# Two attention halves, each followed by top-2 routed experts

A Trainium2 kernel in raw Bass, and a series of changes to it. Each change is traced through the code, then its result is given.

The kernel runs `setup` once and then `project`, `attend`, `route`, `experts` and `combine` for each of two halves, with `finish` clearing the semaphores and joining the engines after every stage. Inside a stage each engine has its own instruction stream, built after `setup` mainly by `loop` from any straight-line steps, a rolled `Fori` and a straight-line tail; n is the item and s the build-time index that picks slots and guards. Most buffers have two slots, chosen by `s % 2`. A `Signal` starts at twice its unit, so `wait` asks for item n and `before` for item n - back, and a `Chain` orders dependent instructions on one engine. Most DMA transfers add 16 to per-slot semaphores, which the engines await before they read or refill a slot.

## The inputs

The reference program's inputs, by name, type and shape:

~~~text
L0_attn_a_x: float32 [16, 256, 128]
L0_attn_a_Wq: float32 [128, 128]
L0_attn_a_bq: float32 [128]
L0_attn_a_Wk: float32 [128, 128]
L0_attn_a_bk: float32 [128]
L0_attn_a_Wv: float32 [128, 128]
L0_attn_a_bv: float32 [128]
L0_attn_b_w_tor: float32 [128, 128]
L0_attn_b_b_tor: float32 [128]
L0_attn_b_in_proj_w: float32 [384, 128]
L0_attn_b_in_proj_b: float32 [384]
L0_attn_b_out_w: float32 [128, 128]
L0_attn_b_out_b: float32 [128]
L0_ffn_Wr: float32 [128, 8]
L0_ffn_Wg: float32 [8, 128, 512]
L0_ffn_Wu: float32 [8, 128, 512]
L0_ffn_Wd: float32 [8, 512, 128]
~~~

## The kernel

This version passes the check below. Parts that the changes do not touch are left out, as marked.

~~~python
from contextlib import ExitStack
import numpy as np
import concourse.bass as bass
from concourse import mybir
F32 = mybir.dt.float32
F32R = mybir.dt.float32r
BF16 = mybir.dt.bfloat16
I32 = mybir.dt.int32
U32 = mybir.dt.uint32
ALU = mybir.AluOpType
ACT = mybir.ActivationFunctionType
X = mybir.AxisListType.X
P = 128
ROWS, POSITIONS, D = 16, 256, 128
TOKENS = ROWS * POSITIONS
TILES = TOKENS // P
HEADS, HD = 16, 8
SCALE = 1.0 / float(np.sqrt(np.float32(HD)))
EPS = 1e-5
BATCH = 4
TB = BATCH * P
BATCHES = TILES // BATCH
SLOTS = 6
STACK = SLOTS * HD
EXPERTS, HIDDEN, TOPK = 8, 512, 2
CHUNKS = HIDDEN // P
DEPTH_SCALE = float(1.0 / np.sqrt(12))
REGION = TOKENS + P
STEPS = 72
SPARE = STEPS - TOPK * TOKENS // P
REGION_ROWS = EXPERTS * REGION + SPARE * P
PAIR = 2 * P
C_IDENT, C_UPPER, C_BIAS, C_MASK_A, C_MASK_B, C_EXPERT, C_BASE, C_STEP, C_ROOT, C_END = (int(x) for x in np.cumsum(
    [0, P, P, 32, 64, 64, EXPERTS, EXPERTS, STEPS, 1]))
def constants():
# ... lines 36 to 48 left out
    c[:, C_BASE:C_STEP] = np.arange(EXPERTS) * REGION
    c[:, C_STEP:C_ROOT] = np.arange(STEPS)
    c[:, C_ROOT] = -0.5
    return c
class Signal:
    def __init__(self, sem, per=1):
        self.sem, self.per = sem, per
    def start(self, eng):
        eng.sem_inc(self.sem, 2 * self.per)
    def wait(self, eng, n, part=None):
        eng.wait_ge(self.sem, n * self.per + (2 * self.per + (self.per if part is None else part)))
    def before(self, eng, n, back):
        eng.wait_ge(self.sem, n * self.per + (3 - back) * self.per)
class Chain:
    def __init__(self, sem, eng, per):
        self.sem, self.eng, self.per = sem, eng, per
        self.count = 0
    def item(self, n):
        self.n, self.count = n, 0
    def link(self, ins):
        ins.then_inc(self.sem, 1)
        self.count += 1
        self.eng.wait_ge(self.sem, self.n * self.per + self.count)
    def close(self):
        assert self.count == self.per, (self.count, self.per)
def settle(k, eng):
    eng.sem_inc(k.idle, 1)
def emptied(eng, sem, n, s, per):
    if s >= 2:
        eng.wait_ge(sem, (n - s % 2) * (per // 2))
def loop(eng, step, first, unroll, passes, end):
    for t in range(first):
        step(t, t)
    if passes:
        with eng.Fori(0, passes) as i:
            for v in range(unroll):
                step(i * unroll + (first + v), first + v)
    for t in range(first + unroll * passes, end):
        step(t, t)
class Kernel:
    pass
def allocate(nc, ctx):
    k = Kernel()
    k.nc = nc
    def sb(name, shape, dt=F32):
        return ctx.enter_context(nc.sbuf_tensor(name, shape, dt))
    k.idle = ctx.enter_context(nc.semaphore("idle"))
    k.used = []
    def sem(name):
        k.used.append(nc.alloc_semaphore(name))
        return k.used[-1]
    k.sem = sem
    k.bank = [ctx.enter_context(nc.psum_tensor(f"bank{i}", [P, 512], F32)) for i in range(8)]
# ... lines 102 to 106 left out
    k.zeros = sb("zeros", [P, D])
    k.table = sb("table", [1, STEPS, 2], I32)
    k.split = sb("split", [P, 5, 2, D], F32R)
    k.wv = [sb("wv_a", [P, D]), sb("wv_b", [P, D])]
# ... lines 111 to 122 left out
def setup(k, d):
# ... lines 124 to 126 left out
    with ExitStack() as ctx:
        stage = ctx.enter_context(nc.sbuf_tensor("stage", [P, 2, 2, HIDDEN], F32))
        raw = ctx.enter_context(nc.sbuf_tensor("raw", [P, 5, D], F32))
# ... lines 130 to 136 left out
        def _(sp):
            for dst, src in fixed:
                sp.dma_start(dst, src).then_inc(loaded, 16)
            for r in range(3):
                sp.dma_start(k.rows[:, r, :], d.rows[r:r + 1, :].to_broadcast([P, D])).then_inc(loaded, 16)
            for e in range(EXPERTS):
                if e >= 2:
                    sp.wait_ge(split_lo, e - 1)
                for j, w in enumerate((d.wg, d.wu)):
                    sp.dma_start(stage[:, e % 2, j, :], w[e, :, :]).then_inc(stage_sem[e % 2], 16)
            sp.wait_ge(staged, 1)
            for j in range(SPARE):
                sp.dma_start(d.routed[EXPERTS * REGION + j * P:EXPERTS * REGION + (j + 1) * P, :],
                             k.zeros[:, :]).then_inc(loaded, 16)
            sp.wait_ge(loaded, 16 * (len(fixed) + 3 + SPARE))
        @block.vector
        def _(dve):
            nc.vector.memset(k.ones[:, :], 1.0)
            nc.vector.memset(k.zeros[:, :], 0.0).then_inc(staged, 1)
            dve.wait_ge(loaded, 16 * (len(fixed) + 3))
            nc.vector.tensor_copy(k.upper[:, :], k.const[:, C_UPPER:C_BIAS])
            nc.vector.tensor_copy(k.split[:, :, 0, :], raw[:, :, :]).then_inc(staged, 1)
            dve.wait_ge(staged, 2)
            nc.vector.tensor_tensor(k.split[:, :, 1, :], raw[:, :, :], k.split[:, :, 0, :].bitcast(F32), ALU.subtract)
            for e in range(EXPERTS):
                dve.wait_ge(split_hi, e + 1)
                nc.vector.tensor_tensor(k.wgu[:, e, :, 1, :], stage[:, e % 2, :, :],
                                        k.wgu[:, e, :, 0, :].bitcast(F32), ALU.subtract).then_inc(split_lo, 1)
        @block.scalar
        def _(act):
            for e in range(EXPERTS):
                act.wait_ge(stage_sem[e % 2], 32 * (e // 2 + 1))
                nc.scalar.activation(k.wgu[:, e, :, 0, :], stage[:, e % 2, :, :], ACT.Copy).then_inc(split_hi, 1)
def normalise(k, chain, n, u, src, moments, rooted, ready, free=None):
    nc = k.nc
# ... lines 172 to 177 left out
    last.then_inc(moments.sem, 1)
    rooted.wait(chain.eng, n)
    if free:
        free()
# ... lines 182 to 192 left out
def project(k, d, half):
# ... lines 194 to 196 left out
    W = [2, 3, 4] if second else [None, 0, 1]
# ... lines 198 to 209 left out
    with ExitStack() as ctx:
        sb = lambda name, shape, dt=F32: ctx.enter_context(nc.sbuf_tensor(f"proj_{tag}_{name}", shape, dt))
# ... lines 212 to 224 left out
        def _(sp):
            def step(n, s):
                u = s % 2
                part2.wait(sp, n)
                at = bass.ds(n * TB, TB)
                for j, (slot, many) in enumerate(((0, 3), (3, 2), (5, 1))):
                    sp.dma_start(d.stack[0, :, slot:slot + many, at],
                                 parts[u][:, j:j + 1, 0, :].to_broadcast([P, many, TB])).then_inc(stored[u], 16)
                    sp.dma_start(d.stack[1, :, slot:slot + many, at], parts[u][:, 0:many, 1, :]).then_inc(stored[u], 16)
                v_out.wait(sp, n)
                sp.dma_start(d.v[at, :].rearrange("(t p) c -> p t c", p=P), v[u][:, :, :]).then_inc(stored[u], 16)
            loop(sp, step, 0, 2, BATCHES // 2, BATCHES)
            for u in range(2):
                sp.wait_ge(stored[u], 16 * stores * BATCHES // 2)
        @block.vector
        def _(dve):
# ... lines 241 to 243 left out
            def step(n, s):
                u = s % 2
                chain.item(n)
                normalise(k, chain, n, u, k.stream, moments, rooted, normed, lambda: turned.before(dve, n, 2))
                chain.close()
                copied.wait(dve, n)
                q_ready.before(dve, n, 2)
                k_ready.before(dve, n, 2)
                nc.vector.tensor_copy(hi[u][:, :], k.xT[u][:, :]).then_inc(high.sem, 1)
                if second:
                    torus.wait(dve, n)
                    torus_copied.wait(dve, n)
                    low.wait(dve, n)
                    nc.vector.tensor_copy(hi[u][:, :], xt[u][:, :]).then_inc(torus_high.sem, 1)
                q_ready.wait(dve, n)
                rest1.before(dve, n, 2)
                part0.before(dve, n, 1)
                nc.vector.tensor_scalar(qk[u][:, 0, :], psq[:, :], k.cols[:, W[1]:W[1] + 1], SCALE,
                                        ALU.add, ALU.mult).then_inc(q_out.sem, 1)
                k_out.wait(dve, n)
                q_out.wait(dve, n)
                emptied(dve, stored[u], n, s, 16 * stores)
                nc.vector.tensor_copy(parts[u][:, 0, :, :], qk[u][:, :, :]).then_inc(part0.sem, 1)
            loop(dve, step, 2, 2, BATCHES // 2 - 1, BATCHES)
        @block.scalar
        def _(act):
            for x in (copied, torus_copied, k_out, v_out, part1):
                x.start(act)
            def step(n, s):
                u = s % 2
                turned.wait(act, n)
                low.before(act, n, 2)
                v_ready.before(act, n, 2)
                nc.scalar.activation(k.xT[u][:, :], psT[u][:, :], ACT.Copy).then_inc(copied.sem, 1)
                if second:
                    torus.wait(act, n)
                    torus_low.before(act, n, 2)
                    nc.scalar.activation(xt[u][:, :], pst[:, :], ACT.Identity, bias=k.cols[:, W[0]:W[0] + 1])\
                        .then_inc(torus_copied.sem, 1)
                k_ready.wait(act, n)
                part0.before(act, n, 2)
                rest1.before(act, n, 2)
                nc.scalar.activation(qk[u][:, 1, :], psk[:, :], ACT.Identity, bias=k.cols[:, W[2]:W[2] + 1])\
                    .then_inc(k_out.sem, 1)
                v_ready.wait(act, n)
                emptied(act, stored[u], n, s, 16 * stores)
                nc.scalar.activation(v[u][:, :, :].rearrange("p t c -> p (t c)"), psv[:, :], ACT.Copy).then_inc(v_out.sem, 1)
                rest1.wait(act, n)
                nc.scalar.activation(parts[u][:, 1, :, :], qk[u][:, :, :], ACT.Copy).then_inc(part1.sem, 1)
            loop(act, step, 2, 2, BATCHES // 2 - 1, BATCHES)
        @block.gpsimd
        def _(pool):
            for x in (rooted, low, torus_low, rest1, part2):
                x.start(pool)
            def step(n, s):
                u = s % 2
                root_of_variance(k, pool, n, u, moments, rooted)
                high.wait(pool, n)
                q_ready.before(pool, n, 2)
                k_ready.before(pool, n, 2)
                nc.gpsimd.tensor_tensor(lo[u][:, :], k.xT[u][:, :], hi[u][:, :].bitcast(F32), ALU.subtract).then_inc(low.sem, 1)
                if second:
                    torus_high.wait(pool, n)
                    nc.gpsimd.tensor_tensor(lo[u][:, :], xt[u][:, :], hi[u][:, :].bitcast(F32), ALU.subtract)\
                        .then_inc(torus_low.sem, 1)
                part0.wait(pool, n)
                nc.gpsimd.tensor_tensor(qk[u][:, :, :], qk[u][:, :, :], parts[u][:, 0, :, :], ALU.subtract).then_inc(rest1.sem, 1)
                part1.wait(pool, n)
                nc.gpsimd.tensor_tensor(parts[u][:, 2, :, :], qk[u][:, :, :], parts[u][:, 1, :, :], ALU.subtract).then_inc(part2.sem, 1)
            loop(pool, step, 0, 2, BATCHES // 2, BATCHES)
        @block.tensor
        def _(pe):
            for x in (turned, torus, q_ready, k_ready, v_ready):
                x.start(pe)
            def step(n, s):
                u = s % 2
                normed.wait(pe, n)
                copied.before(pe, n, 2)
                for t in range(BATCH):
                    last = nc.tensor.transpose(psT[u][:, t * P:(t + 1) * P], k.norm_x[u][:, t, :], k.ident)
                last.then_inc(turned.sem, 1)
                low.wait(pe, n)
                high.wait(pe, n)
                if second:
                    torus_copied.before(pe, n, 1)
                    three(pst, W[0], u).then_inc(torus.sem, 1)
                    torus_high.wait(pe, n)
                    torus_low.wait(pe, n)
                q_out.before(pe, n, 1)
                three(psq, W[1], u).then_inc(q_ready.sem, 1)
                k_out.before(pe, n, 1)
                three(psk, W[2], u).then_inc(k_ready.sem, 1)
                final_copied.wait(pe, n)
                v_out.before(pe, n, 1)
                for t in range(BATCH):
                    last = nc.tensor.matmul(psv[:, t * D:(t + 1) * D], xt[u][:, t * P:(t + 1) * P],
                                            k.wv[half][:, :], start=True, stop=True)
                last.then_inc(v_ready.sem, 1)
            loop(pe, step, 0, 2, BATCHES // 2, BATCHES)
def attend(k, d, half):
# ... lines 344 to 365 left out
    with ExitStack() as ctx:
        sb = lambda name, shape, dt=F32: ctx.enter_context(nc.sbuf_tensor(f"att_{tag}_{name}", shape, dt))
# ... lines 368 to 382 left out
        def _(sp):
            def step(m, s):
                v = s % 2
                if isinstance(m, int) and m < 2:
                    pass
                else:
                    sp.wait_ge(scored.sem, m * 2 + (2 * 1 - 2))
                    sp.wait_ge(values.sem, m * 2 + (2 * 1 - 2))
                at = bass.ds(m * PAIR, PAIR)
                for side, to in ((0, qs), (1, ks)):
                    for a in range(2):
                        src = d.stack[side, :, :, at].rearrange("(h a e) s t -> a (e s) h t", a=2, e=HD)
                        sp.dma_start(to[v][64 * a:64 * a + STACK, :, :], src[a]).then_inc(loaded[v], 16)
                for g in range(group):
                    src = d.v[at, :].rearrange("(b q) c -> q b c", q=blk)
                    sp.dma_start(vd[v][blk * g:blk * (g + 1), :, :], src).then_inc(loaded[v], 16)
            loop(sp, step, 2, 2, (TILES // 2 - 2) // 2, TILES // 2)
        def pair_loaded(eng, n, s):
            eng.wait_ge(loaded[s // 2 % 2], (n - s % 4) * (4 * loads) + 16 * loads)
        @block.gpsimd
        def _(pool):
# ... lines 404 to 411 left out
            def step(n, s):
# ... lines 413 to 421 left out
                if s >= 2 and s - 2 < TILES:
                    m, u = n - 2, s % 2
                    tile = k.stream[:, bass.ds(m, 1), :].rearrange("p a c -> p (a c)")
                    even.wait(pool, m)
                    if second:
                        back.before(pool, m, 2)
                        nc.gpsimd.tensor_tensor(mix[u][:, :], mix[u][:, :], k.rows[:, 1, :], ALU.add).then_inc(summed.sem, 1)
                        mapped_added.before(pool, m, 2)
                        settle(k, pool)
                        nc.gpsimd.tensor_tensor(base[u][:, :], tile, k.rows[:, 2, :], ALU.add).then_inc(based.sem, 1)
                    else:
                        chain.item(m)
                        settle(k, pool)
                        chain.link(nc.gpsimd.tensor_tensor(base[u][:, :], tile, k.rows[:, 0, :], ALU.add))
                        settle(k, pool)
                        nc.gpsimd.tensor_tensor(tile, mix[u][:, :], base[u][:, :], ALU.add).then_inc(summed.sem, 1)
            loop(pool, step, 4, 4, (TILES - 4) // 4, TILES + 2)
        @block.tensor
        def _(pe):
            for x in (scored, turned, mixed, back, mapped):
                x.start(pe)
            def score(n, s):
                pair_loaded(pe, n, s)
                shifted.before(pe, n, 2)
                settle(k, pe)
                u, v = s % 2, s // 2 % 2
                for h in range(rounds):
                    for a in range(2):
                        for b in range(nb):
                            at = slice((s % 2) * P + b * blk, (s % 2) * P + (b + 1) * blk)
                            rows = slice(64 * a, 64 * a + STACK)
                            last = nc.tensor.matmul(psS[u][a][b * blk:(b + 1) * blk, h * blk:(h + 1) * blk],
                                                    qs[v][rows, h, at], ks[v][rows, h, at], start=True, stop=True,
                                                    tile_position=(64 * a, b * blk))
                last.then_inc(scored.sem, 1)
            def mixing(n, s):
# ... lines 458 to 460 left out
                even.before(pe, n, 1)
                flat = lambda b, i: vx[u][:, b, :, :, :].rearrange("p a h e -> p (a h e)")[
                    :, i * group * (HD + 1):(i + 1) * group * (HD + 1)]
                for b in range(nb):
# ... lines 465 to 473 left out
                for i in range(turns):
                    last = nc.tensor.transpose(psP[i // 4][:, (i % 4) * P:(i % 4 + 1) * P],
                                               prob[u][:, i * group:(i + 1) * group, :].rearrange("p h c -> p (h c)"), k.ident)
                last.then_inc(turned.sem, 1)
            def turn_back(n, s):
                summed.wait(pe, n)
                back_copied.before(pe, n, 1)
                mapped_added.before(pe, n, 1)
                nc.tensor.transpose(psE[:, 0:P], mix[s % 2][:, :], k.ident).then_inc(back.sem, 1)
            def map_out(n, s):
                back_copied.wait(pe, n)
                nc.tensor.matmul(psE[:, P:2 * P], mixT[s % 2][:, :], k.wout[:, :], start=True, stop=True).then_inc(mapped.sem, 1)
            def step(n, s):
                if s < TILES:
                    score(n, s)
                if second and 3 <= s < TILES + 3:
                    turn_back(n - 3, s - 3)
                if 2 <= s < TILES + 2:
                    mixing(n - 2, s - 2)
                if 1 <= s < TILES + 1:
                    turn(n - 1, s - 1)
                if second and 3 <= s < TILES + 3:
                    map_out(n - 3, s - 3)
            loop(pe, step, 4, 4, (TILES - 4) // 4, TILES + 3)
        @block.vector
        def _(dve):
            for x in (shifted, even, mapped_added):
                x.start(dve)
            chain = Chain(chain_sem, dve, 3 if second else 2)
            bias = k.const[:, C_BIAS:C_MASK_A].unsqueeze(1).to_broadcast([P, rounds, blk]) if second else None
            def soften(n, s):
                u = s % 2
                chain.item(n)
                scored.wait(dve, n)
                if second:
                    turned.before(dve, n, 2)
                    for a in range(2):
# ... lines 511 to 540 left out
            def add_map(n, s):
                mapped.wait(dve, n)
                based.wait(dve, n)
                nc.vector.tensor_tensor(k.stream[:, bass.ds(n, 1), :].rearrange("p a c -> p (a c)"), psE[:, P:2 * P],
                                        base[s % 2][:, :], ALU.add).then_inc(mapped_added.sem, 1)
            def step(n, s):
                if s < TILES:
                    soften(n, s)
                if s >= TILES:
                    chain.item(n)
                if 2 <= s < TILES + 2:
                    divide(n - 2, s - 2)
                for _ in range(chain.per - chain.count):
                    dve.sem_inc(chain_sem, 1)
                if second and 3 <= s < TILES + 3:
                    add_map(n - 3, s - 3)
            loop(dve, step, 4, 4, (TILES - 4) // 4, TILES + 3)
        @block.scalar
        def _(act):
            for x in (risen, turned_copied, back_copied):
                x.start(act)
            def step(n, s):
                if s < TILES:
                    shifted.wait(act, n)
                    nc.scalar.activation(prob[s % 2][:, :, :], prob[s % 2][:, :, :], ACT.Exp).then_inc(risen.sem, 1)
                if second and 3 <= s < TILES + 3:
                    m, u = n - 3, (s - 3) % 2
                    back.wait(act, m)
                    nc.scalar.activation(mixT[u][:, :], psE[:, 0:P], ACT.Copy).then_inc(back_copied.sem, 1)
                if 1 <= s < TILES + 1:
                    m, u = n - 1, (s - 1) % 2
                    turned.wait(act, m)
                    mixed.before(act, m, 2)
                    half_turns = turns // 2
                    for j in range(2):
                        b, c = (j, 0) if turns == 8 else (0, j * half_turns * P)
                        nc.scalar.activation(probT[u][:, j * half_turns:(j + 1) * half_turns, :].rearrange("p i t -> p (i t)"),
                                             psP[b][:, c:c + half_turns * P], ACT.Copy).then_inc(turned_copied.sem, 1)
            loop(act, step, 4, 4, (TILES - 4) // 4, TILES + 3)
def route(k, d, layer):
    nc = k.nc
    tag = "ab"[layer]
    sem = lambda name, per=1: Signal(k.sem(f"route_{tag}_{name}"), per)
    normed, turned, copied, moments, rooted = sem("normed"), sem("turned"), sem("copied"), sem("moments"), sem("rooted", 2)
    logits, gap, risen, picked, ranked, placed, read = (sem(x) for x in ("logits", "gap", "risen", "picked", "ranked", "placed", "read"))
    sent = [k.sem(f"route_{tag}_sent{u}") for u in range(2)]
    kept = [k.sem(f"route_{tag}_kept{u}") for u in range(2)]
    chain_sem, table_sem, totals, tails, settled = (
        k.sem(f"route_{tag}_{x}") for x in ("chain", "table", "totals", "tails", "settled"))
    per_batch = TOPK * BATCH
    psT = [k.bank[0], k.bank[1]]
    psL, psR, psC = k.bank[2], k.bank[3], k.bank[4]
    with ExitStack() as ctx:
        sb = lambda name, shape, dt=F32: ctx.enter_context(nc.sbuf_tensor(f"route_{tag}_{name}", shape, dt))
# ... lines 595 to 623 left out
        def _(sp):
            def step(n, s):
                u = s % 2
                at = bass.ds(n * TB, TB)
                sp.dma_start(d.kept[at, :].rearrange("(t p) c -> p t c", p=P),
                             k.stream[:, bass.ds(n * BATCH, BATCH), :]).then_inc(kept[u], 16)
            loop(sp, step, 0, 2, BATCHES // 2, BATCHES)
            sp.wait_ge(table_sem, 1)
            for e in range(EXPERTS):
                end = sp.value_load(count_i[0:1, e:e + 1], min_val=0, max_val=TOKENS)
                sp.dma_start(d.routed[bass.ds(end + e * REGION, P), :], k.zeros[:, :]).then_inc(tails, 16)
            sp.wait_ge(settled, 1)
            sp.dma_start(d.route.rearrange("(t p) c -> p t c", p=P), records[:, :, 0:4]).then_inc(tails, 16)
            sp.wait_ge(tails, 16 * (EXPERTS + 1))
            for u in range(2):
                sp.wait_ge(kept[u], 16 * BATCHES // 2)
        @block.gpsimd
        def _(pool):
            rooted.start(pool)
            def step(n, s):
                u = s % 2
                root_of_variance(k, pool, n, u, moments, rooted)
                if isinstance(n, int) and n == 0:
                    return
                send(n - 1, s - 1)
            def send(n, s):
                u = s % 2
                placed.wait(pool, n)
                settle(k, pool)
                for t in range(BATCH):
                    for j in range(TOPK):
                        pool.indirect_dma_start(
                            d.routed[:, :], bass.IndirectOffsetOnAxis(ap=place[u][:, t, j:j + 1], axis=0),
                            k.norm_x[u][:, t, :], None).then_inc(sent[u], 16)
            loop(pool, step, 2, 2, (BATCHES - 2) // 2, BATCHES)
            send(BATCHES - 1, BATCHES - 1)
            for u in range(2):
                pool.wait_ge(sent[u], 16 * per_batch * BATCHES // 2)
        @block.tensor
        def _(pe):
            for x in (turned, logits, ranked):
                x.start(pe)
            def step(n, s):
                u = s % 2
                normed.wait(pe, n)
                copied.before(pe, n, 2)
                for t in range(BATCH):
                    last = nc.tensor.transpose(psT[u][:, t * P:(t + 1) * P], k.norm_x[u][:, t, :], k.ident)
                last.then_inc(turned.sem, 1)
                copied.wait(pe, n)
                read.before(pe, n, 1)
                for t in range(BATCH):
                    last = nc.tensor.matmul(psL[:, t * EXPERTS:(t + 1) * EXPERTS], k.xT[u][:, t * P:(t + 1) * P],
                                            k.wr[:, :], start=True, stop=True)
                last.then_inc(logits.sem, 1)
                picked.wait(pe, n)
                placed.before(pe, n, 1)
                for t in range(BATCH):
                    out = psR[:, t * EXPERTS:(t + 1) * EXPERTS]
                    nc.tensor.matmul(out, k.upper[:, :], both[u][:, t, :], start=True, stop=False)
                    for e in range(t):
                        nc.tensor.matmul(out, k.ones[:, :], both[u][:, e, :], start=False, stop=False)
                    last = nc.tensor.matmul(out, k.ones[:, :], seen[u][:, :], start=False, stop=True)
                last.then_inc(ranked.sem, 1)
            loop(pe, step, 0, 2, BATCHES // 2, BATCHES)
            placed.wait(pe, BATCHES - 1)
            nc.tensor.matmul(psC[:, 0:EXPERTS], k.ones[:, :], seen[BATCHES % 2][:, :], start=True, stop=True).then_inc(totals, 1)
        @block.scalar
        def _(act):
            for x in (copied, risen):
                x.start(act)
            def step(n, s):
                u = s % 2
                turned.wait(act, n)
                logits.before(act, n, 2)
                nc.scalar.activation(k.xT[u][:, :], psT[u][:, :], ACT.Copy).then_inc(copied.sem, 1)
                gap.wait(act, n)
                placed.before(act, n, 2)
                nc.scalar.activation(rise[u][:, :], less[u][:, :], ACT.Exp).then_inc(risen.sem, 1)
            loop(act, step, 0, 2, BATCHES // 2, BATCHES)
        @block.vector
        def _(dve):
            for x in (moments, normed, gap, read, picked, placed):
                x.start(dve)
            chain = Chain(chain_sem, dve, 12)
            nc.vector.memset(seen[0][:, :], 0.0)
            base = k.const[:, C_BASE:C_STEP]
            number = k.const[:, C_EXPERT:C_BASE]
            def step(n, s):
                u = s % 2
                chain.item(n)
                normalise(k, chain, n, u, k.stream, moments, rooted, normed,
                          lambda: emptied(dve, sent[u], n, s, 16 * per_batch))
                logits.wait(dve, n)
                ins = nc.vector.tensor_copy(logit[u][:, :, :], psL[:, 0:BATCH * EXPERTS].rearrange("p (t e) -> p t e", e=EXPERTS))
                ins.then_inc(read.sem, 1)
                read.wait(dve, n)
                settle(k, dve)
                for t in range(BATCH):
                    last = nc.vector.max(top[u][:, t, :], logit[u][:, t, :])
                chain.link(last)
                settle(k, dve)
                for t in range(BATCH):
                    last = nc.vector.max_index(index[u][:, t, :], top[u][:, t, :], logit[u][:, t, :])
# ... lines 728 to 748 left out
                    base.unsqueeze(1).to_broadcast([P, BATCH, EXPERTS]), ALU.add))
                chain.link(nc.vector.tensor_tensor(
                    spot[u][:, :, :, :], hot[u][:, :, :, :],
                    rank[u][:, :, :].unsqueeze(2).to_broadcast([P, BATCH, TOPK, EXPERTS]), ALU.mult))
                chain.link(nc.vector.tensor_reduce(record[u][:, :, 0:TOPK], spot[u][:, :, :, :], X, ALU.add))
                nc.vector.tensor_copy(records[:, bass.ds(n * BATCH, BATCH), :], record[u][:, :, :])
                last = nc.vector.tensor_copy(place[u][:, :, :], record[u][:, :, 0:TOPK])
                last.then_inc(placed.sem, 1)
                chain.close()
            loop(dve, step, 2, 2, BATCHES // 2 - 1, BATCHES)
            links = [0]
            def then(ins):
                ins.then_inc(table_sem, 1)
                links[0] += 1
                dve.wait_ge(table_sem, links[0])
            dve.wait_ge(totals, 1)
            then(nc.vector.tensor_copy(count_i[:, :], psC[:, 0:EXPERTS]))
            then(nc.vector.tensor_scalar(tiles_i[:, :], count_i[:, :], P - 1, None, ALU.add))
            then(nc.vector.tensor_scalar(tiles_i[:, :], tiles_i[:, :], 7, None, ALU.arith_shift_right))
# ... lines 768 to 770 left out
            steps = k.const[0:1, C_STEP:C_ROOT]
            wide = [1, STEPS, EXPERTS]
            then(nc.vector.tensor_tensor(past[:, :, :], steps.unsqueeze(2).to_broadcast(wide),
                                         upto[0:1, :].unsqueeze(1).to_broadcast(wide), ALU.is_ge))
# ... lines 775 to 793 left out
def experts(k, d, layer):
    nc = k.nc
    tag = "ab"[layer]
    sem = lambda name, per=1: Signal(k.sem(f"moe_{tag}_{name}"), per)
    turned, high, low, gated, upped, glowing, hidden = (sem(x) for x in ("turned", "high", "low", "gated", "upped", "glowing", "hidden"))
    crossed, crossed_copied, downed, out_ready = sem("crossed"), sem("crossed_copied"), sem("downed"), sem("out_ready")
    loaded = [k.sem(f"moe_{tag}_loaded{u}") for u in range(2)]
    stored = [k.sem(f"moe_{tag}_stored{u}") for u in range(2)]
    psG, psU = k.bank[0:2], k.bank[2:4]
    psH, psX, psY = k.bank[4], k.bank[5], k.bank[6]
    FIRST, PASSES = 3, (STEPS - 4) // 2
    with ExitStack() as ctx:
        sb = lambda name, shape, dt=F32: ctx.enter_context(nc.sbuf_tensor(f"moe_{tag}_{name}", shape, dt))
        rows = [sb(f"rows{u}", [P, D]) for u in range(2)]
        hi = [sb(f"hi{u}", [P, P], F32R) for u in range(2)]
        lo = [sb(f"lo{u}", [P, P], F32R) for u in range(2)]
        glow = [sb(f"glow{u}", [P, HIDDEN]) for u in range(2)]
        hid = [sb(f"hid{u}", [P, HIDDEN]) for u in range(2)]
        hidT = [sb(f"hidT{u}", [P, HIDDEN]) for u in range(2)]
        out = [sb(f"out{u}", [P, D]) for u in range(2)]
        block = ctx.enter_context(nc.Block())
        @block.sync
        def _(sp):
            def step(n, s):
                u = s % 2
                row = sp.value_load(k.table[0:1, bass.ds(n, 1), 0:1].rearrange("p a c -> p (a c)"), min_val=0, max_val=REGION_ROWS - P)
                if s >= 2:
                    turned.before(sp, n, 2)
                sp.dma_start(rows[u][:, :], d.routed[bass.ds(row, P), :]).then_inc(loaded[u], 16)
            loop(sp, step, FIRST, 2, PASSES, STEPS)
        @block.gpsimd
        def _(pool):
            def step(n, s):
                u = s % 2
                out_ready.wait(pool, n)
                settle(k, pool)
                pool.dma_start(d.expert[bass.ds(n * P, P), :], out[u][:, :]).then_inc(stored[u], 16)
            loop(pool, step, FIRST, 2, PASSES, STEPS)
            for u in range(2):
                pool.wait_ge(stored[u], 16 * STEPS // 2)
        @block.tensor
        def _(pe):
# ... lines 836 to 871 left out
            def step(n, s):
                if s < STEPS:
                    up(n, s)
                if s >= 1:
                    down(n - 1, s - 1)
                if s + 1 < STEPS:
                    turn(n + 1, s + 1)
                if s < STEPS:
                    cross(n, s)
            loop(pe, step, FIRST, 2, PASSES, STEPS + 1)
        @block.scalar
        def _(act):
            for x in (high, glowing, crossed_copied):
                x.start(act)
            def halve(n, s):
                u = s % 2
                turned.wait(act, n)
                upped.before(act, n, 2)
                nc.scalar.activation(hi[u][:, :], psX[:, 0:P], ACT.Copy).then_inc(high.sem, 1)
            halve(0, 0)
            def step(n, s):
                u = s % 2
                gated.wait(act, n)
                hidden.before(act, n, 2)
                nc.scalar.activation(glow[u][:, :], psG[u][:, :], ACT.Silu).then_inc(glowing.sem, 1)
                if s + 1 < STEPS:
                    halve(n + 1, s + 1)
                crossed.wait(act, n)
                downed.before(act, n, 2)
                nc.scalar.activation(hidT[u][:, :], psH[:, :], ACT.Copy).then_inc(crossed_copied.sem, 1)
            loop(act, step, FIRST, 2, PASSES, STEPS)
        @block.vector
        def _(dve):
            for x in (low, hidden, out_ready):
                x.start(dve)
            def halve(n, s):
                u = s % 2
                high.wait(dve, n)
                upped.before(dve, n, 2)
                nc.vector.tensor_tensor(lo[u][:, :], psX[:, 0:P], hi[u][:, :].bitcast(F32), ALU.subtract).then_inc(low.sem, 1)
            def give(n, s):
                u = s % 2
                downed.wait(dve, n)
                emptied(dve, stored[u], n, s, 16)
                nc.vector.tensor_copy(out[u][:, :], psY[:, 0:D]).then_inc(out_ready.sem, 1)
            halve(0, 0)
            def step(n, s):
                u = s % 2
                if s < STEPS:
                    upped.wait(dve, n)
                    glowing.wait(dve, n)
                    crossed.before(dve, n, 2)
                    nc.vector.tensor_tensor(hid[u][:, :], psU[u][:, :], glow[u][:, :], ALU.mult).then_inc(hidden.sem, 1)
                if s + 1 < STEPS:
                    halve(n + 1, s + 1)
                if s >= 1:
                    give(n - 1, s - 1)
            loop(dve, step, FIRST, 2, PASSES, STEPS + 1)
def combine(k, d, layer):
    nc = k.nc
    tag = "ab"[layer]
    last_layer = layer == 1
    sem = lambda name, per=1: Signal(k.sem(f"join_{tag}_{name}"), per)
    placed, first, joined = sem("placed"), sem("first"), sem("joined")
    loaded = [k.sem(f"join_{tag}_loaded{u}") for u in range(4)]
    fetched = [k.sem(f"join_{tag}_fetched{u}") for u in range(4)]
    stored = [k.sem(f"join_{tag}_stored{u}") for u in range(4)]
    by_position = lambda ap, n: ap.rearrange("(s b) c -> b s c", s=ROWS)[bass.ds(n * (P // ROWS), P // ROWS), :, :]
    with ExitStack() as ctx:
        sb = lambda name, shape, dt=F32: ctx.enter_context(nc.sbuf_tensor(f"join_{tag}_{name}", shape, dt))
# ... lines 942 to 947 left out
        def _(sp):
            def step(n, s):
                u = s % 4
                if last_layer:
                    at = bass.ds(n * P, P)
                    src = [(kept[u], d.kept[at, :]), (record[u], d.route[at, :])]
                else:
                    src = [(kept[u], by_position(d.kept, n)), (record[u], by_position(d.route, n))]
                if s >= 4:
                    sp.wait_ge(joined.sem, n - 1)
                if last_layer and s >= 4:
                    sp.wait_ge(stored[u], (n - s % 4) * 4)
                for dst, ap in src:
                    sp.dma_start(dst[:, :], ap).then_inc(loaded[u], 16)
            loop(sp, step, 4, 4, (TILES - 4) // 4, TILES)
        if last_layer:
            @block.scalar
            def _(act):
                def step(n, s):
                    u = s % 4
                    joined.wait(act, n)
                    act.dma_start(by_position(d.out, n), kept[u][:, :]).then_inc(stored[u], 16)
                loop(act, step, 0, 4, TILES // 4, TILES)
                for u in range(4):
                    act.wait_ge(stored[u], 16 * TILES // 4)
        @block.gpsimd
        def _(pool):
            def step(n, s):
                u = s % 4
                placed.wait(pool, n)
                if s >= 4:
                    pool.wait_ge(joined.sem, n - 1)
                settle(k, pool)
                for j in range(TOPK):
                    pool.indirect_dma_start(got[u][:, j, :], None, d.expert[:, :],
                                            bass.IndirectOffsetOnAxis(ap=place[u][:, j:j + 1], axis=0)).then_inc(fetched[u], 16)
            loop(pool, step, 4, 4, (TILES - 4) // 4, TILES)
        @block.vector
        def _(dve):
            for x in (placed, first, joined):
                x.start(dve)
            def ready(n, s):
                u = s % 4
                dve.wait_ge(loaded[u], (n - s % 4) * 8 + 32)
                nc.vector.tensor_copy(place[u][:, :], record[u][:, 0:TOPK]).then_inc(placed.sem, 1)
            def join(n, s):
                u = s % 4
                dve.wait_ge(fetched[u], (n - s % 4) * 8 + 32)
                nc.vector.scalar_tensor_tensor(kept[u][:, :], got[u][:, 0, :], record[u][:, 2:3], kept[u][:, :],
                                               ALU.mult, ALU.add).then_inc(first.sem, 1)
                first.wait(dve, n)
                to = kept[u][:, :] if last_layer else k.stream[:, bass.ds(n, 1), :].rearrange("p a c -> p (a c)")
                nc.vector.scalar_tensor_tensor(to, got[u][:, 1, :], record[u][:, 3:4], kept[u][:, :],
                                               ALU.mult, ALU.add).then_inc(joined.sem, 1)
            def step(n, s):
                if s < TILES:
                    ready(n, s)
                if s >= 2:
                    join(n - 2, s - 2)
            loop(dve, step, 4, 4, (TILES - 4) // 4, TILES + 2)
def finish(k):
    k.nc.clear_and_free_semaphores(k.used)
    k.used = []
    k.nc.all_engine_barrier()
def build(nc, d):
    with ExitStack() as ctx:
        k = allocate(nc, ctx)
        stages = [(setup,), (project, 0), (attend, 0), (route, 0), (experts, 0), (combine, 0),
                  (project, 1), (attend, 1), (route, 1), (experts, 1), (combine, 1)]
        for stage, *half in stages:
            stage(k, d, *half)
            finish(k)
class Arrays:
    pass
_P = "L0_attn_a_", "L0_attn_b_", "L0_ffn_"
def kernel(**inputs):
    import numpy as _np
    import concourse.bacc as _bacc
    from concourse import mybir as _mybir
    from concourse.bass_utils import run_bass_kernel_spmd as _run
    a, b, f = ({n[len(p):]: _np.asarray(v) for n, v in inputs.items() if n.startswith(p)} for p in _P)
    E_ = D
# ... lines 1030 to 1043 left out
    for name, v in given.items():
        v = _np.ascontiguousarray(v)
        arrays[f"in_{name}"] = v
        ap[name] = nc.dram_tensor(f"in_{name}", v.shape, _mybir.dt.from_np(v.dtype), kind="ExternalInput").ap()
    d.x, d.w_split, d.wout, d.wr, d.cols, d.rows = (ap[n] for n in ("x", "w_split", "wout", "wr", "cols", "rows"))
    d.wv, d.wg, d.wu, d.wd, d.const = [ap["wv_a"], ap["wv_b"]], ap["wg"], ap["wu"], ap["wd"], ap["const"]
    scratch = lambda name, shape, dt: nc.dram_tensor(name, shape, dt).ap()
    d.stack = scratch("stack", (2, D, SLOTS, TOKENS), BF16)
    d.v = scratch("v_rows", (TOKENS, D), F32)
    d.routed = scratch("routed", (REGION_ROWS, D), F32)
    d.expert = scratch("expert_out", (STEPS * P, D), F32)
    d.kept = scratch("kept", (TOKENS, D), F32)
    d.route = scratch("route", (TOKENS, 4), F32)
    d.out = nc.dram_tensor("out", (TOKENS, D), _mybir.dt.float32, kind="ExternalOutput").ap()
    build(nc, d)
    r = _run(nc, [arrays], core_ids=[0])
    return _np.asarray(r.results[0]["out"]).reshape(ROWS, POSITIONS, D)
~~~

## The check

Each version is built for the chip and then run in the instruction-level simulator with its race detector on. The run must end, and the outputs must be finite and agree with the reference within bounds. A version can fail by a data race (a PSUM bank conflict among them), a semaphore race, a deadlock, NaN or inf, wrong values, a read of memory that it has not written, or a refusal by the build. The simulator fills memory that was never written with NaN and refuses most reads of bytes that still belong to an earlier tile.

## Change 1, to the kernel above

~~~diff
--- before.py
+++ after.py
@@ -73,9 +73,6 @@
         assert self.count == self.per, (self.count, self.per)
 def settle(k, eng):
     eng.sem_inc(k.idle, 1)
-def emptied(eng, sem, n, s, per):
-    if s >= 2:
-        eng.wait_ge(sem, (n - s % 2) * (per // 2))
 def loop(eng, step, first, unroll, passes, end):
     for t in range(first):
         step(t, t)
@@ -262,9 +259,9 @@
                                         ALU.add, ALU.mult).then_inc(q_out.sem, 1)
                 k_out.wait(dve, n)
                 q_out.wait(dve, n)
-                emptied(dve, stored[u], n, s, 16 * stores)
+                dve.wait_ge(stored[u], (n - s % 2) * (8 * stores))
                 nc.vector.tensor_copy(parts[u][:, 0, :, :], qk[u][:, :, :]).then_inc(part0.sem, 1)
-            loop(dve, step, 2, 2, BATCHES // 2 - 1, BATCHES)
+            loop(dve, step, 0, 2, BATCHES // 2, BATCHES)
         @block.scalar
         def _(act):
             for x in (copied, torus_copied, k_out, v_out, part1):
@@ -286,11 +283,11 @@
                 nc.scalar.activation(qk[u][:, 1, :], psk[:, :], ACT.Identity, bias=k.cols[:, W[2]:W[2] + 1])\
                     .then_inc(k_out.sem, 1)
                 v_ready.wait(act, n)
-                emptied(act, stored[u], n, s, 16 * stores)
+                act.wait_ge(stored[u], (n - s % 2) * (8 * stores))
                 nc.scalar.activation(v[u][:, :, :].rearrange("p t c -> p (t c)"), psv[:, :], ACT.Copy).then_inc(v_out.sem, 1)
                 rest1.wait(act, n)
                 nc.scalar.activation(parts[u][:, 1, :, :], qk[u][:, :, :], ACT.Copy).then_inc(part1.sem, 1)
-            loop(act, step, 2, 2, BATCHES // 2 - 1, BATCHES)
+            loop(act, step, 0, 2, BATCHES // 2, BATCHES)
         @block.gpsimd
         def _(pool):
             for x in (rooted, low, torus_low, rest1, part2):
@@ -713,7 +710,7 @@
                 u = s % 2
                 chain.item(n)
                 normalise(k, chain, n, u, k.stream, moments, rooted, normed,
-                          lambda: emptied(dve, sent[u], n, s, 16 * per_batch))
+                          lambda: dve.wait_ge(sent[u], (n - s % 2) * (8 * per_batch)))
                 logits.wait(dve, n)
                 ins = nc.vector.tensor_copy(logit[u][:, :, :], psL[:, 0:BATCH * EXPERTS].rearrange("p (t e) -> p t e", e=EXPERTS))
                 ins.then_inc(read.sem, 1)
@@ -755,7 +752,7 @@
                 last = nc.vector.tensor_copy(place[u][:, :, :], record[u][:, :, 0:TOPK])
                 last.then_inc(placed.sem, 1)
                 chain.close()
-            loop(dve, step, 2, 2, BATCHES // 2 - 1, BATCHES)
+            loop(dve, step, 0, 2, BATCHES // 2, BATCHES)
             links = [0]
             def then(ins):
                 ins.then_inc(table_sem, 1)
@@ -801,7 +798,7 @@
     stored = [k.sem(f"moe_{tag}_stored{u}") for u in range(2)]
     psG, psU = k.bank[0:2], k.bank[2:4]
     psH, psX, psY = k.bank[4], k.bank[5], k.bank[6]
-    FIRST, PASSES = 3, (STEPS - 4) // 2
+    FIRST, PASSES = 2, (STEPS - 4) // 2
     with ExitStack() as ctx:
         sb = lambda name, shape, dt=F32: ctx.enter_context(nc.sbuf_tensor(f"moe_{tag}_{name}", shape, dt))
         rows = [sb(f"rows{u}", [P, D]) for u in range(2)]
@@ -912,7 +909,7 @@
             def give(n, s):
                 u = s % 2
                 downed.wait(dve, n)
-                emptied(dve, stored[u], n, s, 16)
+                dve.wait_ge(stored[u], (n - s % 2) * 8)
                 nc.vector.tensor_copy(out[u][:, :], psY[:, 0:D]).then_inc(out_ready.sem, 1)
             halve(0, 0)
             def step(n, s):
~~~

The change deletes `emptied`, puts unconditional `wait_ge` calls in its place, rolls several loops in `project` and `route` from batch 0, and lowers `FIRST` in `experts` to 2. Two things are to be checked: whether each new threshold on `stored[u]` and `sent[u]` equals the slot's earlier DMA increments, zero at first use, and whether every `s`-dependent choice holds for all passes of the rolled loops.

In `project` the SP step starts six transfers from `parts[u]` and one from `v[u]`, each adding 16 to `stored[u]`, so seven `stores` add 112 a batch. `(n - s % 2) * (8 * stores)` gives 0, 0, 112, 112, 224 for batches 0 to 4. In `route`, `send` adds 8 x 16 = 128 to `sent[u]`, and `(n - s % 2) * (8 * per_batch)` gives 0, 0, 128, 128. In `experts` one store adds 16, and `(n - s % 2) * 8` gives 0, 0, 16, 16. An item's own transfers start only after its buffer is filled, so each threshold counts exactly the slot's earlier ones.

The loops rolled from 0 make four passes with n = 2i + v and s = v, so slot parity agrees and the waits need no guard on s.

With `FIRST` at 2 and 34 passes, s is 2 or 3 while n runs from 2 to 69. The printed guards `s >= 1`, `s >= 2` and `s + 1 < STEPS` are true for both, and correctly so for every such n. `give(n - 1, s - 1)` receives 1 or 2 and waits either way. Steps 70 to 72 are straight-line, with s equal to n.

Verdict: it passes the check.

Result: the version passed the check.

## Change 2, on top of change 1

~~~diff
--- before.py
+++ after.py
@@ -477,7 +477,6 @@
                 back_copied.before(pe, n, 1)
                 mapped_added.before(pe, n, 1)
                 nc.tensor.transpose(psE[:, 0:P], mix[s % 2][:, :], k.ident).then_inc(back.sem, 1)
-            def map_out(n, s):
                 back_copied.wait(pe, n)
                 nc.tensor.matmul(psE[:, P:2 * P], mixT[s % 2][:, :], k.wout[:, :], start=True, stop=True).then_inc(mapped.sem, 1)
             def step(n, s):
@@ -489,8 +488,6 @@
                     mixing(n - 2, s - 2)
                 if 1 <= s < TILES + 1:
                     turn(n - 1, s - 1)
-                if second and 3 <= s < TILES + 3:
-                    map_out(n - 3, s - 3)
             loop(pe, step, 4, 4, (TILES - 4) // 4, TILES + 3)
         @block.vector
         def _(dve):
@@ -560,10 +557,6 @@
                 if s < TILES:
                     shifted.wait(act, n)
                     nc.scalar.activation(prob[s % 2][:, :, :], prob[s % 2][:, :, :], ACT.Exp).then_inc(risen.sem, 1)
-                if second and 3 <= s < TILES + 3:
-                    m, u = n - 3, (s - 3) % 2
-                    back.wait(act, m)
-                    nc.scalar.activation(mixT[u][:, :], psE[:, 0:P], ACT.Copy).then_inc(back_copied.sem, 1)
                 if 1 <= s < TILES + 1:
                     m, u = n - 1, (s - 1) % 2
                     turned.wait(act, m)
@@ -573,6 +566,10 @@
                         b, c = (j, 0) if turns == 8 else (0, j * half_turns * P)
                         nc.scalar.activation(probT[u][:, j * half_turns:(j + 1) * half_turns, :].rearrange("p i t -> p (i t)"),
                                              psP[b][:, c:c + half_turns * P], ACT.Copy).then_inc(turned_copied.sem, 1)
+                if second and 3 <= s < TILES + 3:
+                    m, u = n - 3, (s - 3) % 2
+                    back.wait(act, m)
+                    nc.scalar.activation(mixT[u][:, :], psE[:, 0:P], ACT.Copy).then_inc(back_copied.sem, 1)
             loop(act, step, 4, 4, (TILES - 4) // 4, TILES + 3)
 def route(k, d, layer):
     nc = k.nc
~~~

The change folds `map_out` into `turn_back` on the tensor engine and moves the scalar engine's `mixT` copy behind its `probT` copies. Two things are to be checked: whether `back_copied` can be reached without a `turned` increment that the tensor engine issues only after `turn_back`, and whether `psE[:, P:2 * P]` is written only after `add_map` has read the previous tile.

In the second half, step 3 of the tensor engine issues `score(3)`, `turn_back(0)`, `mixing(1)` and `turn(2)` in that order. `turn_back(0)` increments `back` and then runs `back_copied.wait(pe, 0)`, which needs 3; `back_copied` holds the 2 from its `start`. The Trainium skill's page "TensorE: Matmul & The Clock Gate" states that matmuls start and complete in program order, so the transposes of `turn(2)` stay behind this wait.

Step 3 of the scalar engine runs the `Exp`, then `turned.wait(act, 2)` and the `probT` copies, and only then `back.wait(act, 0)` and the copy that increments `back_copied`. `turned.wait(act, 2)` needs 5. The start gave 2, and `turn(0)` and `turn(1)` made it 4; the fifth increment belongs to `turn(2)`. The tensor engine thus holds `turn(2)` until `back_copied` is 3, while the scalar engine holds `back_copied` at 2 until `turned` is 5. Neither can move.

The second place is in order: `mapped_added.before(pe, n, 1)` precedes both the transpose and the matmul, so `add_map` has read the previous tile. The circle closes at the first mapped tile.

Verdict: it deadlocks.

Result: the version deadlocked.

~~~text
DeadlockException: Deadlock detected!
simulate(): machine quiescent with 18 timeline(s) still parked — deadlock:
  core 0 I-4434: parked on SemWait { wait: SyncWait { sync_type: semaphore, id: 107, ant_name: Some("att_b_mixed"), wait_mode: sem_ge_imm, wait_value: Some(4), wait_reg: None }, receive_overhead_ns: 35 }
  core 0 I-4435: parked on DeviceAcquire { device: Engine { engine: Pool, component: WAIT_STAGE }, role: OTHER, parts: DeviceParts { mask: 65535, mode: 0 } }
  core 0 I-4436: parked on DeviceAcquire { device: Engine { engine: Pool, component: WAIT_STAGE }, role: OTHER, parts: DeviceParts { mask: 65535, mode: 0 } }
  core 0 I-4437: parked on DeviceAcquire { device: Engine { engine: Pool, component: WAIT_STAGE }, role: OTHER, parts: DeviceParts { mask: 65535, mode: 0 } }
[cut]
~~~

## Change 3, on top of change 1

~~~diff
--- before.py
+++ after.py
@@ -428,9 +428,7 @@
                         nc.gpsimd.tensor_tensor(base[u][:, :], tile, k.rows[:, 2, :], ALU.add).then_inc(based.sem, 1)
                     else:
                         chain.item(m)
-                        settle(k, pool)
                         chain.link(nc.gpsimd.tensor_tensor(base[u][:, :], tile, k.rows[:, 0, :], ALU.add))
-                        settle(k, pool)
                         nc.gpsimd.tensor_tensor(tile, mix[u][:, :], base[u][:, :], ALU.add).then_inc(summed.sem, 1)
             loop(pool, step, 4, 4, (TILES - 4) // 4, TILES + 2)
         @block.tensor
@@ -440,7 +438,6 @@
             def score(n, s):
                 pair_loaded(pe, n, s)
                 shifted.before(pe, n, 2)
-                settle(k, pe)
                 u, v = s % 2, s // 2 % 2
                 for h in range(rounds):
                     for a in range(2):
~~~

The change removes three `settle` calls in `attend`, two around the gpsimd additions of the first half and one in `score`. Two things are to be checked: whether the waits on `even` and `pool_sem` alone order the accesses to `mix[u]`, `base[u]` and `tile`, and whether the waits on `loaded` and `shifted` still hold the first matmul of `score` with no `idle` increment between.

`settle` is `eng.sem_inc(k.idle, 1)`: it raises a semaphore and waits for nothing. In the first half `even.wait(pool, m)` stands ahead of both additions, so `mix[u]` is read behind item m's `even`. The first addition reads `tile` and writes `base[u]`. `chain.link` attaches an increment to it and waits for that increment before the second addition, which reads `base[u]` and overwrites `tile`.

`base` has two slots. Before item m + 2 rewrites `base[u]`, the link of item m + 1 has completed. The Trainium skill's page "GPSIMD Engine Reference" says that a core starts an instruction once its share of the one before is finished, so item m's second addition is done by then.

In `score`, `pair_loaded` asks for `16 * loads` at tiles 0 to 3 and `32 * loads` at tiles 4 to 7, the slot's earlier loads plus the pair's own. `shifted.before(pe, n, 2)` needs n + 1, which is the start's 2 plus tiles 0 to n - 2. Both waits stand in the tensor stream ahead of the first matmul, and neither counts `idle`.

Verdict: it passes the check.

Result: the version passed the check.

## Change 4, on top of change 1

~~~diff
--- before.py
+++ after.py
@@ -477,7 +477,6 @@
                 back_copied.before(pe, n, 1)
                 mapped_added.before(pe, n, 1)
                 nc.tensor.transpose(psE[:, 0:P], mix[s % 2][:, :], k.ident).then_inc(back.sem, 1)
-            def map_out(n, s):
                 back_copied.wait(pe, n)
                 nc.tensor.matmul(psE[:, P:2 * P], mixT[s % 2][:, :], k.wout[:, :], start=True, stop=True).then_inc(mapped.sem, 1)
             def step(n, s):
@@ -489,8 +488,6 @@
                     mixing(n - 2, s - 2)
                 if 1 <= s < TILES + 1:
                     turn(n - 1, s - 1)
-                if second and 3 <= s < TILES + 3:
-                    map_out(n - 3, s - 3)
             loop(pe, step, 4, 4, (TILES - 4) // 4, TILES + 3)
         @block.vector
         def _(dve):
~~~

The change folds `map_out` into `turn_back`, so the tensor engine transposes and maps a tile before `mixing` and `turn`; the scalar engine's order stays. Two things are to be checked: whether the scalar engine reaches its `back_copied` increment without anything the tensor engine issues after `turn_back`, and whether the `shifted` increment that the preceding `Exp` awaits depends only on tensor work already issued.

In the second half, the scalar engine's step n runs `shifted.wait(act, n)` and the `Exp`, then `back.wait(act, m)` for tile n - 3 and the copy that increments `back_copied`. Its wait on `turned` for tile n - 1 comes after that. The scalar step before it awaited `turned` for tile n - 2, which tensor step n - 1 issues. At step 3 `back_copied.wait(pe, 0)` needs 3 against the start's 2, and the copy that supplies the third needs `back` at 3, incremented just ahead of that wait. Nothing behind `turn_back` is required.

`soften(n)` waits on `scored` for tile n, incremented by `score(n)` ahead of `turn_back`, and on `turned.before(dve, n, 2)`, met by `turn(n - 2)` in tensor step n - 1. The vector step before it ends with `add_map(n - 4)`, whose `mapped` comes from `turn_back(n - 4)`, also in tensor step n - 1. `shifted` therefore rests on work already issued.

`psE` passes from transpose to scalar copy, to matmul, to `add_map` through `back`, `back_copied`, `mapped` and `mapped_added`, so one engine uses it at a time.

Verdict: it passes the check.

Result: the version passed the check.

## Change 5, to the kernel above

~~~diff
--- before.py
+++ after.py
@@ -262,9 +262,9 @@
                                         ALU.add, ALU.mult).then_inc(q_out.sem, 1)
                 k_out.wait(dve, n)
                 q_out.wait(dve, n)
-                emptied(dve, stored[u], n, s, 16 * stores)
+                dve.wait_ge(stored[u], (n - s % 2) * (8 * stores))
                 nc.vector.tensor_copy(parts[u][:, 0, :, :], qk[u][:, :, :]).then_inc(part0.sem, 1)
-            loop(dve, step, 2, 2, BATCHES // 2 - 1, BATCHES)
+            loop(dve, step, 0, 2, BATCHES // 2, BATCHES)
         @block.scalar
         def _(act):
             for x in (copied, torus_copied, k_out, v_out, part1):
~~~

The change replaces the vector engine's `emptied` call in `project` with an unconditional wait on `stored[u]` and rolls its loop from batch 0. Two things are to be checked: whether `(n - s % 2) * (8 * stores)` equals the increments from all earlier stores of slot `u`, zero for the first two batches, and whether the `before` waits and `chain` counts hold at batches 0 and 1 inside the loop.

The SP step for batch n starts seven transfers on `stored[u]`: two in each of three rounds from `parts[u]`, and one from `v[u]`. Each adds 16, so a batch adds `16 * stores` = 112. `(n - s % 2) * (8 * stores)` is 0 for batches 0 and 1, 112 for 2 and 3, 224 for 4 and 5: 112 for each earlier batch of the slot. Batch n's own transfers stand behind `part2.wait(sp, n)`, and `part2` needs this batch's `part0`, so they cannot make up the count. The copy into `parts[u][:, 0, :, :]` follows every earlier read of it.

The loop now makes four passes with n = 2i + v and s = v; s gives only a parity, which n shares. `turned`, `q_ready`, `k_ready` and `rest1` with back 2 need n + 1, which is 1 and 2 at batches 0 and 1, met by the start of 2. `part0.before(dve, n, 1)` needs n + 2, the same numbers as in the straight-line steps. `chain.item(n)` resets the count and `chain.close()` holds each batch to `per` links, so `self.n * self.per + self.count` continues from the batch before.

Verdict: it passes the check.

Result: the version passed the check.

## Change 6, to the kernel above

~~~diff
--- before.py
+++ after.py
@@ -286,11 +286,11 @@
                 nc.scalar.activation(qk[u][:, 1, :], psk[:, :], ACT.Identity, bias=k.cols[:, W[2]:W[2] + 1])\
                     .then_inc(k_out.sem, 1)
                 v_ready.wait(act, n)
-                emptied(act, stored[u], n, s, 16 * stores)
+                act.wait_ge(stored[u], (n - s % 2) * (8 * stores))
                 nc.scalar.activation(v[u][:, :, :].rearrange("p t c -> p (t c)"), psv[:, :], ACT.Copy).then_inc(v_out.sem, 1)
                 rest1.wait(act, n)
                 nc.scalar.activation(parts[u][:, 1, :, :], qk[u][:, :, :], ACT.Copy).then_inc(part1.sem, 1)
-            loop(act, step, 2, 2, BATCHES // 2 - 1, BATCHES)
+            loop(act, step, 0, 2, BATCHES // 2, BATCHES)
         @block.gpsimd
         def _(pool):
             for x in (rooted, low, torus_low, rest1, part2):
~~~

The change replaces the scalar engine's `emptied` call in `project` with an unconditional wait on `stored[u]` and rolls its loop from batch 0. Two things are to be checked: whether `(n - s % 2) * (8 * stores)` covers exactly the earlier stores that read `v[u]`, being zero for the first two batches, and whether the `before` waits on `low`, `v_ready`, `part0` and `rest1` hold at batches 0 and 1.

`v[u]` is read by one SP transfer per batch, and six more read `parts[u]`; all seven add 16 to `stored[u]`, so a batch adds `16 * stores` = 112. `(n - s % 2) * (8 * stores)` is 0 at batches 0 and 1, 112 at 2 and 3, 224 at 4 and 5. The Trainium skill's page "DMA: Bandwidth & Descriptors" warns that a partial count does not tell which bytes have landed; here the threshold is the full sum of the slot's earlier transfers. Batch n's own cannot add to it: they follow `part2.wait(sp, n)`, `part2` follows `part1`, and the scalar engine issues `part1` after this wait. The copy into `v[u]` is behind every earlier read.

The loop makes four passes with n = 2i + v and s = v, and s is used only as `s % 2`. `low.before`, `v_ready.before`, `part0.before` and `rest1.before` all have back 2 and need n + 1, which is 1 and 2 at batches 0 and 1. `low` and `rest1` are started at 2 by gpsimd and `v_ready` by the tensor engine; `part0` keeps the thresholds of the straight-line steps. All four are expressions in n, so rolling leaves them unchanged.

Verdict: it passes the check.

Result: the version passed the check.

## Change 7, to the kernel above

~~~diff
--- before.py
+++ after.py
@@ -801,7 +801,7 @@
     stored = [k.sem(f"moe_{tag}_stored{u}") for u in range(2)]
     psG, psU = k.bank[0:2], k.bank[2:4]
     psH, psX, psY = k.bank[4], k.bank[5], k.bank[6]
-    FIRST, PASSES = 3, (STEPS - 4) // 2
+    FIRST, PASSES = 2, (STEPS - 4) // 2
     with ExitStack() as ctx:
         sb = lambda name, shape, dt=F32: ctx.enter_context(nc.sbuf_tensor(f"moe_{tag}_{name}", shape, dt))
         rows = [sb(f"rows{u}", [P, D]) for u in range(2)]
@@ -912,7 +912,7 @@
             def give(n, s):
                 u = s % 2
                 downed.wait(dve, n)
-                emptied(dve, stored[u], n, s, 16)
+                dve.wait_ge(stored[u], (n - s % 2) * 8)
                 nc.vector.tensor_copy(out[u][:, :], psY[:, 0:D]).then_inc(out_ready.sem, 1)
             halve(0, 0)
             def step(n, s):
~~~

The change lowers `FIRST` in `experts` from 3 to 2 and replaces the `emptied` call in `give` with an unconditional wait on `stored[u]`. Two things are to be checked: whether `(n - s % 2) * 8` counts exactly the earlier stores from `out[u]` when the rolled loop calls `give(n - 1, s - 1)`, and whether slot parity and `s` guards on every engine hold for loops rolled from 2.

The gpsimd step for tile m stores `out[u]` once, adding 16 to `stored[u]`, and only after `out_ready.wait(pool, m)`; `give` raises `out_ready` behind its own wait. Tile m has (m - m % 2)/2 earlier tiles in its slot, hence (m - m % 2) x 8 earlier increments. With `FIRST` at 2, rolled s is 2 or 3, so `give(n - 1, s - 1)` receives 1 or 2. For s - 1 = 1, tiles 1, 3, 5 wait for 0, 16, 32; for s - 1 = 2, tiles 2, 4, 6 wait for 16, 32, 48. The straight-line `give(0, 0)` waits for 0. Each copy into `out[u]` follows the slot's earlier stores.

`PASSES` is 34, so n = 2i + 2 + v covers 2 to 69 with s = 2 + v of the same parity. On the SP, `if s >= 2` is true for both, and tiles 0 and 1 skip it as first users of `rows[u]`. `s < STEPS`, `s >= 1` and `s + 1 < STEPS` are true for both, and n + 1 reaches at most 70. Steps 70 and 71, with 72 on the tensor and vector engines, are straight-line, so s equals n and the last guards close exactly.

Verdict: it passes the check.

Result: the version passed the check.
